# Layer-norm handoffs revised in a two-stream GCN/LSTM/attention kernel: VectorE statistics step and GpSimd centring step

A Trainium2 kernel in raw Bass, reviewed for correctness before it was run.

## The reference

~~~python
import numpy as np
import jax
import jax.numpy as jnp
def _softmax(x, axis=-1):
    return jax.nn.softmax(x, axis=axis)
def _gelu(x):
    return jax.nn.gelu(x, approximate=True)
def _silu(x):
    return jax.nn.silu(x)
def _sigmoid(x):
    return jax.nn.sigmoid(x)
def _layernorm(x, axis=-1, eps=1e-05):
    m = jnp.mean(x, axis=axis, keepdims=True)
    v = jnp.var(x, axis=axis, keepdims=True)
    return (x - m) / jnp.sqrt(v + eps)
def _scatter_add(tgt, idx, src, axis=0):
    return tgt.at[idx].add(src)
def _segment_sum(src, seg, n):
    return jax.ops.segment_sum(src, seg, n)
kernel_name = 'mk_adj_preln_d2_adj_r2_d6cfcb'
def setup_inputs(seed: int=0):
    np.random.seed(seed)
    _w = jnp.asarray
    def _rec_inputs():
        import jax
        import jax.numpy as jnp
        _gk = jax.random.key(seed)
        x = -0.000125 + 0.9999 * jax.random.normal(jax.random.fold_in(_gk, 1), (128, 128, 128), jnp.float32)
        _a = jax.random.bernoulli(jax.random.fold_in(_gk, 2), 0.03125, (128, 128))
        _a = jnp.logical_or(_a, jnp.swapaxes(_a, -1, -2))
        _a = jnp.logical_or(_a, jnp.eye(128, dtype=bool))
        _af = _a.astype(jnp.float32)
        _af = _af * jax.random.uniform(jax.random.fold_in(_gk, 3), (128, 128), jnp.float32, 0.05, 0.000488281)
        adj = _af
        return (x, adj)
    x, adj = _rec_inputs()
    def _L0_gnn_setup():
        import jax, jax.numpy as jnp
        import numpy as np
        B, T, D, H = (64, 1024, 128, 128)
        MAX_SKIP = 4
        def _lstm_last(Wih, Whh, bih, bhh, xs):
            N, _, Hd = xs.shape
            bias = bih + bhh
            def step(carry, x_t):
                h, c = carry
                g = x_t @ Wih.T + h @ Whh.T + bias
                i, f, gg, o = jnp.split(g, 4, axis=-1)
                c = jax.nn.sigmoid(f) * c + jax.nn.sigmoid(i) * jnp.tanh(gg)
                h = jax.nn.sigmoid(o) * jnp.tanh(c)
                return ((h, c), None)
            init = (jnp.zeros((N, Hd), xs.dtype), jnp.zeros((N, Hd), xs.dtype))
            (h_last, _), _ = jax.lax.scan(step, init, jnp.swapaxes(xs, 0, 1))
            return h_last
        key = jax.random.key(seed)
        ks = jax.random.split(key, 8)
        s = 0.05
        x = jax.random.normal(ks[0], (B, T, D), jnp.float32)
        adj = jax.random.uniform(ks[1], (T, T), jnp.float32) / T
        Wg0 = jax.random.normal(ks[2], (D, H), jnp.float32) * s
        bg0 = jnp.zeros((H,), jnp.float32)
        Wg1 = jax.random.normal(ks[3], (H, H), jnp.float32) * s
        bg1 = jnp.zeros((H,), jnp.float32)
        Wih = jax.random.normal(ks[4], (MAX_SKIP, 4 * H, H), jnp.float32) * s
        Whh = jax.random.normal(ks[5], (MAX_SKIP, 4 * H, H), jnp.float32) * s
        bih = jax.random.normal(ks[6], (MAX_SKIP, 4 * H), jnp.float32) * s
        bhh = jax.random.normal(ks[7], (MAX_SKIP, 4 * H), jnp.float32) * s
        return dict(x=x, adj=adj, Wg0=Wg0, bg0=bg0, Wg1=Wg1, bg1=bg1, Wih=Wih, Whh=Whh, bih=bih, bhh=bhh)
    _L0_gnn_all = _L0_gnn_setup()
    _L0_gnn_in = {k: v for k, v in _L0_gnn_all.items() if k in ('Wg0', 'bg0', 'Wg1', 'bg1', 'Wih', 'Whh', 'bih', 'bhh')}
    del _L0_gnn_all
    def _L1_gnn_setup():
        import jax, jax.numpy as jnp
        import numpy as np
        ALPHA = 0.2
        key = jax.random.key(seed)
        k1, k2, k3, k4 = jax.random.split(key, 4)
        B, N, Fin, Fout = (8, 1024, 128, 128)
        h = jax.random.normal(k1, (B, N, Fin), dtype=jnp.float32)
        adj = jax.random.randint(k2, (N, N), 0, 2).astype(jnp.float32)
        adj = jnp.maximum(adj, jnp.eye(N, dtype=jnp.float32))
        def xavier(k, shape, gain=1.414):
            fan_in, fan_out = (shape[0], shape[1])
            a = gain * np.sqrt(6.0 / (fan_in + fan_out))
            return jax.random.uniform(k, shape, dtype=jnp.float32, minval=-a, maxval=a)
        W = xavier(k3, (Fin, Fout))
        a = xavier(k4, (2 * Fout, 1))
        return {'h': h, 'adj_matrix': adj, 'W': W, 'a': a}
    _L1_gnn_all = _L1_gnn_setup()
    _L1_gnn_in = {k: v for k, v in _L1_gnn_all.items() if k in ('W', 'a')}
    del _L1_gnn_all
    return {'x': x, 'adj': adj, 'L0_gnn_Wg0': _L0_gnn_in['Wg0'], 'L0_gnn_bg0': _L0_gnn_in['bg0'], 'L0_gnn_Wg1': _L0_gnn_in['Wg1'], 'L0_gnn_bg1': _L0_gnn_in['bg1'], 'L0_gnn_Wih': _L0_gnn_in['Wih'], 'L0_gnn_Whh': _L0_gnn_in['Whh'], 'L0_gnn_bih': _L0_gnn_in['bih'], 'L0_gnn_bhh': _L0_gnn_in['bhh'], 'L1_gnn_W': _L1_gnn_in['W'], 'L1_gnn_a': _L1_gnn_in['a']}
def reference(x, adj, L0_gnn_Wg0, L0_gnn_bg0, L0_gnn_Wg1, L0_gnn_bg1, L0_gnn_Wih, L0_gnn_Whh, L0_gnn_bih, L0_gnn_bhh, L1_gnn_W, L1_gnn_a):
    import jax
    import jax.numpy as jnp
    def _L0_gnn_ref(x, adj, Wg0, bg0, Wg1, bg1, Wih, Whh, bih, bhh):
        import jax, jax.numpy as jnp
        import numpy as np
        B, T, D, H = (64, 1024, 128, 128)
        MAX_SKIP = 4
        def _lstm_last(Wih, Whh, bih, bhh, xs):
            N, _, Hd = xs.shape
            bias = bih + bhh
            def step(carry, x_t):
                h, c = carry
                g = x_t @ Wih.T + h @ Whh.T + bias
                i, f, gg, o = jnp.split(g, 4, axis=-1)
                c = jax.nn.sigmoid(f) * c + jax.nn.sigmoid(i) * jnp.tanh(gg)
                h = jax.nn.sigmoid(o) * jnp.tanh(c)
                return ((h, c), None)
            init = (jnp.zeros((N, Hd), xs.dtype), jnp.zeros((N, Hd), xs.dtype))
            (h_last, _), _ = jax.lax.scan(step, init, jnp.swapaxes(xs, 0, 1))
            return h_last
        h = jax.nn.relu(jnp.einsum('ts,bsh->bth', adj, x @ Wg0 + bg0))
        h = jax.nn.relu(jnp.einsum('ts,bsh->bth', adj, h @ Wg1 + bg1))
        Bv, Tv, Hd = h.shape
        for p in range(1, MAX_SKIP + 1):
            nw = Tv // p
            wins = h[:, :nw * p, :].reshape(Bv * nw, p, Hd)
            last = _lstm_last(Wih[p - 1], Whh[p - 1], bih[p - 1], bhh[p - 1], wins)
            idx = jnp.arange(nw) * p + (p - 1)
            h = h.at[:, idx, :].set(last.reshape(Bv, nw, Hd))
        return h
    def _L1_gnn_ref(h, adj_matrix, W, a):
        import jax, jax.numpy as jnp
        import numpy as np
        ALPHA = 0.2
        Fout = W.shape[1]
        Wh = jnp.einsum('bnf,fo->bno', h, W)
        a1, a2 = (a[:Fout, 0], a[Fout:, 0])
        s1 = Wh @ a1
        s2 = Wh @ a2
        e = s1[:, :, None] + s2[:, None, :]
        e = jnp.where(e >= 0, e, ALPHA * e)
        e = jnp.where(adj_matrix[None] == 0, -jnp.inf, e)
        attention = jax.nn.softmax(e, axis=-1)
        h_prime = jnp.einsum('bij,bjo->bio', attention, Wh)
        return h_prime
    h = jnp.maximum(_layernorm(x, axis=-1), 0.0)
    x = x + _L0_gnn_ref(h, adj, L0_gnn_Wg0, L0_gnn_bg0, L0_gnn_Wg1, L0_gnn_bg1, L0_gnn_Wih, L0_gnn_Whh, L0_gnn_bih, L0_gnn_bhh)
    h = jnp.maximum(_layernorm(x, axis=-1), 0.0)
    x = x + _L1_gnn_ref(h, adj, L1_gnn_W, L1_gnn_a)
    return x
_drawn_inputs = setup_inputs
def setup_inputs(seed=0):
    import zlib
    import numpy as np
    out = dict(_drawn_inputs(seed))
    spreads = {'L0_gnn_bg0': (0.0, 0.8), 'L0_gnn_bg1': (0.0, 0.8)}
    factors = {'L0_gnn_Wg0': 8.0,
     'L0_gnn_Wg1': 8.0,
     'L0_gnn_Wih': 8.0,
     'L0_gnn_Whh': 8.0,
     'L0_gnn_bih': 2.876,
     'L0_gnn_bhh': 2.872}
    for name, (base, spread) in spreads.items():
        noise = np.random.default_rng([zlib.crc32(name.encode()), seed]).standard_normal(out[name].shape)
        drawn = base * np.exp(spread * noise) if base else spread * noise
        out[name] = jnp.asarray(drawn.astype(out[name].dtype))
    for name, factor in factors.items():
        out[name] = (out[name] * factor).astype(out[name].dtype)
    return out
~~~

## The kernel before

This version failed with a data race:

~~~text
RaceCondition: Single-core race (core 0)
WRITE(hn_b) without proper synchronization with prior op READ(hn_b) which is PE instruction #3603, but this WRITE is only synchronized with PE instructions through #3602.
Prior Instruction I-3779 :  PE Matmult wait:S[dve_emptied_b]>=R[PE_tmp_3776] out=[dt.float32@ps0_b_set:[[512, 128], [1, 128]]] in=[dt.float32@ident_set:[[128, 128], [1, 128]], dt.float32@hn_b_set:[[1024, 128], [1, 128]]] start_tensor_calc=True stop_tensor_calc=True is_transpose=True tile_size=(128, 128) tile_position=(0, 0) 
Current Instruction I-306 :  PL TensorTensor out=[dt.float32@hn_b_set:[[1024, 128], [1, 1024]]] in=[dt.float32@XM_set:R[Pool_tmp_317][[16384, 128], [1, 1024]], dt.float32@mv_b_set:[[16, 128], [2, 8], [0, 128]]] op=AluOpType.subtract  update:S[centred_b]++1
Prior Instruction Traceback:
  File 
~~~

~~~python
import concourse.bass as bass
from concourse import mybir
from contextlib import ExitStack
fp32 = mybir.dt.float32
fp32r = mybir.dt.float32r
bf16 = mybir.dt.bfloat16
ALU = mybir.AluOpType
ACT = mybir.ActivationFunctionType
AX = mybir.AxisListType
P = 128
BATCHES = 128
EPS = 1e-5
ALPHA = 0.2
MASKED = -(2.0 ** 100)
STREAMS = 2
GB = 8
ROUNDS = BATCHES // (STREAMS * GB)
COLS = GB * P
BANK = 512
NBANK = 4
BB = BANK // P
GATES = 4
I, F, G, O = range(GATES)
MAX_SKIP = 4
STEPS = [(1, 0, 0), (1, 0, 1)] + [(p, k, None) for p in range(2, MAX_SKIP + 1) for k in range(p)]
NSTEP = len(STEPS)
def gates_of(step):
    return (I, G, O) if STEPS[step][1] == 0 else (I, G, F, O)
def width_of(step):
    p, _, half = STEPS[step]
    return GB // 2 * P if half is not None else GB * (P // p)
def _blocks():
    first, emptied_by = {}, []
    for stage, n, engine in (("U0", 2, "act"), ("H1", 2, "act"), ("M1", 2, "dve"), ("H2", 2, "dve")):
        first[stage] = len(emptied_by)
        emptied_by += [engine] * n
    for step in range(NSTEP):
        first[step] = len(emptied_by)
        emptied_by += ["act"] * len(gates_of(step))
    first["T"] = len(emptied_by)
    emptied_by += ["dve"] * 2
    return first, emptied_by
FIRST, EMPTIED_BY = _blocks()
NBLOCK = len(EMPTIED_BY)
ACT_BY = [EMPTIED_BY[:n + 1].count("act") for n in range(NBLOCK)]
DVE_BY = [EMPTIED_BY[:n + 1].count("dve") for n in range(NBLOCK)]
ACT_ALL, DVE_ALL = ACT_BY[-1], DVE_BY[-1]
FORGETS = [sum(STEPS[s][1] > 0 for s in range(n + 1)) for n in range(NSTEP)]
NFORGET = FORGETS[-1]
WX = P + 2
TRIPLES = [(0, 3), (3, 6), (6, 8)]
GAT_BLOCKS = {"T2": (0, 2), "WH": (2, 3), "S2": (5, 2), "PT": (7, 2), "OUT": (9, 3)}
GAT_NBLOCK = 12
def build(nc, x, adj, adjT, Wg0, bg0, Wg1, bg1, WihT, WhhT, bih, bhh, W, WT, a, out):
    ctx = ExitStack()
    with ctx:
        def sb(name, shape, dt=fp32):
            return ctx.enter_context(nc.sbuf_tensor(name, shape, dt))
        def sem(name):
            return ctx.enter_context(nc.semaphore(name))
        XM = sb("XM", [P, BATCHES * P])
        W_x_hi, W_x_lo, W_h_hi, W_h_lo = (sb(n, [P, MAX_SKIP * GATES * P], fp32r)
                                          for n in ("W_x_hi", "W_x_lo", "W_h_hi", "W_h_lo"))
        adjT_sb = sb("adjT_sb", [P, P])
        adj_sb = sb("adj_sb", [P, P])
        Wg0_sb = sb("Wg0_sb", [P, P])
        Wg1_sb = sb("Wg1_sb", [P, P])
        bg1_bc = sb("bg1_bc", [P, P])
        bias_ih = sb("bias_ih", [P, MAX_SKIP * GATES])
        bias_hh = sb("bias_hh", [P, MAX_SKIP * GATES])
        bias = sb("bias", [P, MAX_SKIP * GATES])
        ones = sb("ones", [P, P])
        ident = sb("ident", [P, P])
        ident16 = sb("ident16", [P, P], bf16)
        mask16 = sb("mask16", [P, P], bf16)
        W_ext = sb("W_ext", [P, WX])
        Wa2_bc = sb("Wa2_bc", [P, P])
        WT_sb = sb("WT_sb", [P, P])
        a_sb = sb("a_sb", [P, 2])
        neg_half = sb("neg_half", [P, GB])
        pick_hi = sb("pick_hi", [4, 2])
        pick_lo = sb("pick_lo", [4, 2])
        b0_raw = sb("b0_raw", [4, P])
        b0_parts = sb("b0_parts", [4, 2 * P], fp32r)
        b0_rows = sb("b0_rows", [4, P], fp32r)
        r_raw = sb("r_raw", [4, BANK])
        r_parts = sb("r_parts", [4, 2 * BANK], fp32r)
        r_rows = sb("r_rows", [4, BANK], fp32r)
        tmp_rows = sb("tmp_rows", [4, BANK])
        class Stream:
            pass
        streams = []
        for s in range(STREAMS):
            S = Stream()
            S.s = s
            c = "ab"[s]
            S.hn = sb("hn_" + c, [P, COLS])
            S.h1 = S.hn
            S.U = sb("U_" + c, [P, COLS])
            S.m1 = S.U
            S.h_hi = sb("h_hi_" + c, [P, COLS], fp32r)
            S.h_lo = sb("h_lo_" + c, [P, COLS], fp32r)
            S.H = sb("H_" + c, [P, COLS])
            S.gate = [sb(f"gates{j}_" + c, [P, GATES, BANK]) for j in range(2)]
            S.cell = [sb(f"cell{j}_" + c, [P, BANK]) for j in range(2)]
            S.t_hi = sb("t_hi_" + c, [P, BANK], fp32r)
            S.t_lo = sb("t_lo_" + c, [P, BANK], fp32r)
            S.stats = sb("stats_" + c, [P, GB, 6])
            S.mv = sb("mv_" + c, [P, GB, 2])
            S.var = sb("var_" + c, [P, GB])
            S.rstd = sb("rstd_" + c, [P, GB])
            S.top = sb("top_" + c, [P, GB])
            S.top2 = sb("top2_" + c, [P, GB])
            S.rsum = sb("rsum_" + c, [P, GB])
            S.ps = [ctx.enter_context(nc.psum_tensor(f"ps{j}_" + c, [P, BANK], fp32)) for j in range(NBANK)]
            for name in ("x_in", "mm_done", "act_emptied", "dve_emptied", "mixed", "cell_ready", "tanh_ready",
                         "forget_ready", "h_whole", "h_hi_ready", "h_split", "stats_ready", "moments_ready",
                         "var_ready", "rstd_ready", "centred", "hn_ready",
                         "scores_top", "scores_chain", "exp_ready", "scores_ready", "rsum_ready", "normed",
                         "x_out"):
                setattr_ = S.__dict__.__setitem__
                setattr_(name, sem(f"{name}_{c}"))
            S.hT = S.U
            S.WhX = S.gate[1][:, :, :].rearrange("p g n -> p (g n)")[:, 0:GB * WX].rearrange("p (b c) -> p b c", c=WX)
            S.prob = S.H
            S.PT = S.gate[0][:, 0:2, :].rearrange("p g n -> p (g n)")
            streams.append(S)
        A, B = streams
        consts_in = sem("consts_in")
        weights_in = [sem(f"weights_in{n}") for n in range(2)]
        fills = sem("fills")
        diag_ready = sem("diag_ready")
        weights_split = sem("weights_split")
        prep_mm = sem("prep_mm")
        prep_dve = sem("prep_dve")
        small = sem("small")
        ones_ready = sem("ones_ready")
        raw_x = [A.gate[0], B.gate[0]]
        CONSTS = 11 * 16
        def cols(S, g, n=COLS, at=0):
            start = (g * STREAMS + S.s) * COLS + at
            if isinstance(start, int):
                return XM[:, start:start + n]
            return XM[:, bass.ds(start, n)]
        def by_batch(ap, b=GB):
            return ap.rearrange("p (b c) -> p b c", b=b)
        def windows(buf, step):
            p, k, half = STEPS[step]
            if half is not None:
                return buf[:, half * BANK:(half + 1) * BANK]
            nw = P // p
            v = by_batch(buf[:, :])[:, :, 0:nw * p].rearrange("q b (w p) -> q b w p", p=p)
            return v[:, :, :, k]
        def tile(ap, step):
            n = width_of(step)
            if STEPS[step][2] is not None:
                return ap[:, 0:n]
            return ap[:, 0:n].rearrange("p (b w) -> p b w", b=GB)
        def bufs(step):
            return step % 2 if step < 2 else 0
        def pe_free(pe, S, g, n):
            if n < NBANK:
                pe.wait_ge(S.act_emptied, g * ACT_ALL)
                pe.wait_ge(S.dve_emptied, g * DVE_ALL)
            elif EMPTIED_BY[n - NBANK] == "act":
                pe.wait_ge(S.act_emptied, g * ACT_ALL + ACT_BY[n - NBANK])
            else:
                pe.wait_ge(S.dve_emptied, g * DVE_ALL + DVE_BY[n - NBANK])
        def pe_job(pe, S, g, job):
            mm = nc.tensor.matmul
            if job == "U0":
                pe.wait_ge(S.hn_ready, g + 1)
                for j in range(2):
                    n = FIRST["U0"] + j
                    pe_free(pe, S, g, n)
                    for b in range(BB):
                        c = (j * BB + b) * P
                        last = mm(S.ps[n % NBANK][:, b * P:(b + 1) * P], S.hn[:, c:c + P], adjT_sb[:, :],
                                  start=(b == 0), stop=True, skip_group_check=True)
                    last.then_inc(S.mm_done, 1)
            elif job == "H1":
                for j in range(2):
                    n = FIRST["H1"] + j
                    pe_free(pe, S, g, n)
                    pe.wait_ge(S.act_emptied, g * ACT_ALL + ACT_BY[FIRST["U0"] + j])
                    mm(S.ps[n % NBANK][:, :], Wg0_sb[:, :], S.U[:, j * BANK:(j + 1) * BANK], start=True, stop=False)
                    mm(S.ps[n % NBANK][:, :], b0_rows[:, :], r_rows[:, :], start=False, stop=True)\
                        .then_inc(S.mm_done, 1)
            elif job == "M1":
                for j in range(2):
                    n = FIRST["M1"] + j
                    pe_free(pe, S, g, n)
                    pe.wait_ge(S.act_emptied, g * ACT_ALL + ACT_BY[FIRST["H1"] + j])
                    for b in range(BB):
                        c = (j * BB + b) * P
                        last = mm(S.ps[n % NBANK][:, b * P:(b + 1) * P], S.h1[:, c:c + P], Wg1_sb[:, :],
                                  start=(b == 0), stop=True, skip_group_check=True)
                    last.then_inc(S.mm_done, 1)
            elif job == "H2":
                for j in range(2):
                    n = FIRST["H2"] + j
                    pe_free(pe, S, g, n)
                    pe.wait_ge(S.dve_emptied, g * DVE_ALL + DVE_BY[FIRST["M1"] + j])
                    for b in range(BB):
                        c = (j * BB + b) * P
                        last = mm(S.ps[n % NBANK][:, b * P:(b + 1) * P], S.m1[:, c:c + P], adjT_sb[:, :],
                                  start=(b == 0), stop=True, skip_group_check=True)
                    last.then_inc(S.mm_done, 1)
            elif job == "T":
                pe.wait_ge(S.h_whole, (g + 1) * NSTEP)
                for j in range(2):
                    n = FIRST["T"] + j
                    pe_free(pe, S, g, n)
                    for b in range(BB):
                        c = (j * BB + b) * P
                        last = nc.tensor.transpose(S.ps[n % NBANK][:, b * P:(b + 1) * P], S.H[:, c:c + P], ident[:, :])
                    last.then_inc(S.mm_done, 1)
            else:
                step = job
                p, k, half = STEPS[step]
                n0 = FIRST[step]
                w = width_of(step)
                gates = gates_of(step)
                if half is not None:
                    pe.wait_ge(S.dve_emptied, g * DVE_ALL + DVE_BY[FIRST["H2"] + half])
                elif k == 0:
                    pe.wait_ge(S.h_split, g * (NSTEP - 1) + step)
                x_hi, x_lo = windows(S.h_hi, step), windows(S.h_lo, step)
                for m, gate in enumerate(gates):
                    n = n0 + m
                    pe_free(pe, S, g, n)
                    ps = tile(S.ps[n % NBANK], step)
                    c = ((p - 1) * GATES + gate) * P
                    mm(ps, W_x_hi[:, c:c + P], x_hi, start=True, stop=False)
                    mm(ps, W_x_hi[:, c:c + P], x_lo, start=False, stop=False)
                    last = mm(ps, W_x_lo[:, c:c + P], x_hi, start=False, stop=(k == 0))
                    if k == 0:
                        last.then_inc(S.mm_done, 1)
                if k:
                    pe.wait_ge(S.h_split, g * (NSTEP - 1) + step)
                    for m, gate in enumerate(gates):
                        ps = tile(S.ps[(n0 + m) % NBANK], step)
                        c = ((p - 1) * GATES + gate) * P
                        h_hi, h_lo = tile(S.t_hi, step), tile(S.t_lo, step)
                        mm(ps, W_h_hi[:, c:c + P], h_hi, start=False, stop=False)
                        mm(ps, W_h_hi[:, c:c + P], h_lo, start=False, stop=False)
                        mm(ps, W_h_lo[:, c:c + P], h_hi, start=False, stop=True).then_inc(S.mm_done, 1)
        def act_job(act, S, g, job):
            done = g * NBLOCK
            def empty(n, out_ap, func, **kw):
                act.wait_ge(S.mm_done, done + n + 1)
                ps = S.ps[n % NBANK][:, :]
                nc.scalar.activation(out_ap, ps, func, **kw).then_inc(S.act_emptied, 1)
            if job == "U0":
                for j in range(2):
                    empty(FIRST["U0"] + j, S.U[:, j * BANK:(j + 1) * BANK], ACT.Copy)
            elif job == "H1":
                for j in range(2):
                    empty(FIRST["H1"] + j, S.h1[:, j * BANK:(j + 1) * BANK], ACT.Relu)
            elif job == "H2":
                for j in range(2):
                    n = FIRST["H2"] + j
                    act.wait_ge(S.mm_done, done + n + 1)
                    nc.scalar.activation(S.h_hi[:, j * BANK:(j + 1) * BANK], S.ps[n % NBANK][:, :], ACT.Relu)\
                        .then_inc(S.mixed, 1)
            elif isinstance(job, int):
                step = job
                p, k, half = STEPS[step]
                w = width_of(step)
                gate = S.gate[bufs(step)]
                if half is not None:
                    if half == 0:
                        act.wait_ge(S.h_whole, g * NSTEP)
                for m, q in enumerate(gates_of(step)):
                    n = FIRST[step] + m
                    act.wait_ge(S.mm_done, done + n + 1)
                    c = (p - 1) * GATES + q
                    nc.scalar.activation(gate[:, q, 0:w], S.ps[n % NBANK][:, 0:w],
                                         ACT.Tanh if q == G else ACT.Sigmoid,
                                         bias=bias[:, c:c + 1]).then_inc(S.act_emptied, 1)
                act.wait_ge(S.cell_ready, g * NSTEP + step + 1)
                nc.scalar.activation(gate[:, G, 0:w], S.cell[bufs(step)][:, 0:w], ACT.Tanh)\
                    .then_inc(S.tanh_ready, 1)
        def dve_norm(dve, S, g, x_from_dma):
            if x_from_dma:
                dve.wait_ge(S.x_in, (g + 1) * 16)
            for b in range(GB):
                last = nc.vector.bn_stats(S.stats[:, b, :], cols(S, g, P, b * P))
            last.then_inc(S.stats_ready, 1)
            dve.wait_ge(consts_in, CONSTS)
            dve.wait_ge(S.stats_ready, g + 1 + (0 if x_from_dma else ROUNDS))
            for b in range(GB):
                last = nc.vector.bn_aggr(S.mv[:, b, :], S.stats[:, b, :])
            last.then_inc(S.moments_ready, 1)
            dve.wait_ge(S.moments_ready, g + 1 + (0 if x_from_dma else ROUNDS))
            nc.vector.tensor_scalar(S.var[:, :], S.mv[:, :, 1], EPS, None, ALU.add).then_inc(S.var_ready, 1)
        def dve_norm_end(dve, S, g, x_from_dma):
            r = 0 if x_from_dma else ROUNDS
            dve.wait_ge(S.centred, g + 1 + r)
            dve.wait_ge(S.rstd_ready, g + 1 + r)
            nc.vector.scalar_tensor_tensor(by_batch(S.hn[:, :]), by_batch(S.hn[:, :]), 0.0,
                                           S.rstd[:, :].unsqueeze(2).to_broadcast([P, GB, P]),
                                           ALU.max, ALU.mult).then_inc(S.hn_ready, 1)
        def dve_job(dve, S, g, job):
            done = g * NBLOCK
            if job == "M1":
                for j in range(2):
                    n = FIRST["M1"] + j
                    dve.wait_ge(S.mm_done, done + n + 1)
                    nc.vector.tensor_tensor(by_batch(S.m1[:, j * BANK:(j + 1) * BANK], BB),
                                            by_batch(S.ps[n % NBANK][:, :], BB),
                                            bg1_bc[:, :].unsqueeze(1).to_broadcast([P, BB, P]), ALU.add)\
                        .then_inc(S.dve_emptied, 1)
            elif job == "H2":
                for j in range(2):
                    n = FIRST["H2"] + j
                    sl = slice(j * BANK, (j + 1) * BANK)
                    dve.wait_ge(S.mixed, g * 2 + j + 1)
                    nc.vector.scalar_tensor_tensor(S.h_lo[:, sl], S.ps[n % NBANK][:, :], 0.0,
                                                   S.h_hi[:, sl].bitcast(fp32), ALU.max, ALU.subtract)\
                        .then_inc(S.dve_emptied, 1)
            elif job == "T":
                for j in range(2):
                    n = FIRST["T"] + j
                    dve.wait_ge(S.mm_done, done + n + 1)
                    xs = cols(S, g, BANK, j * BANK)
                    nc.vector.tensor_tensor(xs, xs, S.ps[n % NBANK][:, :], ALU.add).then_inc(S.dve_emptied, 1)
            elif isinstance(job, int):
                step = job
                p, k, half = STEPS[step]
                w = width_of(step)
                gate = S.gate[bufs(step)]
                cell = S.cell[bufs(step)]
                n = FIRST[step]
                final = k == p - 1
                dve.wait_ge(S.act_emptied, g * ACT_ALL + ACT_BY[n + 1])
                if k == 0:
                    nc.vector.tensor_tensor(cell[:, 0:w], gate[:, I, 0:w], gate[:, G, 0:w], ALU.mult)\
                        .then_inc(S.cell_ready, 1)
                else:
                    nc.vector.tensor_tensor(gate[:, I, 0:w], gate[:, I, 0:w], gate[:, G, 0:w], ALU.mult)\
                        .then_inc(S.scores_chain, 1)
                    dve.wait_ge(S.scores_chain, g * NFORGET + FORGETS[step])
                    dve.wait_ge(S.forget_ready, g * NFORGET + FORGETS[step])
                    nc.vector.tensor_tensor(cell[:, 0:w], gate[:, I, 0:w], gate[:, F, 0:w], ALU.add)\
                        .then_inc(S.cell_ready, 1)
                dve.wait_ge(S.tanh_ready, g * NSTEP + step + 1)
                o, t = tile(gate[:, O, :], step), tile(gate[:, G, :], step)
                whole = windows(S.H, step) if final else o
                nc.vector.tensor_tensor(whole, o, t, ALU.mult).then_inc(S.h_whole, 1)
                if step == NSTEP - 1:
                    return
                hi = windows(S.h_hi, step) if final else tile(S.t_hi, step)
                lo = windows(S.h_lo, step) if final else tile(S.t_lo, step)
                dve.wait_ge(S.h_whole, g * NSTEP + step + 1)
                nc.vector.tensor_copy(hi, whole).then_inc(S.h_hi_ready, 1)
                dve.wait_ge(S.h_hi_ready, g * (NSTEP - 1) + step + 1)
                nc.vector.tensor_tensor(lo, whole, hi.bitcast(fp32), ALU.subtract).then_inc(S.h_split, 1)
        def pool_norm(pool, S, g, x_from_dma):
            r = 0 if x_from_dma else ROUNDS
            pool.wait_ge(S.moments_ready, g + 1 + r)
            nc.gpsimd.tensor_tensor(by_batch(S.hn[:, :]), by_batch(cols(S, g)),
                                    S.mv[:, :, 0:1].to_broadcast([P, GB, P]), ALU.subtract).then_inc(S.centred, 1)
            pool.wait_ge(S.var_ready, g + 1 + r)
            nc.gpsimd.tensor_tensor(S.rstd[:, :], S.var[:, :], neg_half[:, :], ALU.pow).then_inc(S.rstd_ready, 1)
        def pool_job(pool, S, g, job):
            if isinstance(job, int) and STEPS[job][1] > 0:
                step = job
                w = width_of(step)
                gate = S.gate[bufs(step)]
                pool.wait_ge(S.act_emptied, g * ACT_ALL + ACT_BY[FIRST[step] + 2])
                nc.gpsimd.tensor_tensor(gate[:, F, 0:w], gate[:, F, 0:w], S.cell[bufs(step)][:, 0:w], ALU.mult)\
                    .then_inc(S.forget_ready, 1)
        FRONT = ["U0", "H1", "M1", "H2", 0, 1, 2, 3]
        BACK = list(range(4, NSTEP)) + ["T"]
        NORM_AT = 1
        def rounds(eng, job, norm=None, norm_end=None):
            if norm:
                norm(eng, B, 0, True)
                norm_end and norm_end(eng, B, 0, True)
                norm(eng, A, 0, True)
                norm_end and norm_end(eng, A, 0, True)
            for j in FRONT:
                job(eng, B, 0, j)
            def one(g, more):
                for n, (ja, jb) in enumerate(zip(FRONT, BACK)):
                    job(eng, A, g, ja)
                    job(eng, B, g, jb)
                    if more and norm and n == NORM_AT:
                        norm(eng, B, g + 1, True)
                    if more and norm_end and n == NORM_AT + 2:
                        norm_end(eng, B, g + 1, True)
                for n, ja in enumerate(BACK):
                    job(eng, A, g, ja)
                    if more:
                        job(eng, B, g + 1, FRONT[n])
                        if norm and n == NORM_AT:
                            norm(eng, A, g + 1, True)
                        if norm_end and n == NORM_AT + 2:
                            norm_end(eng, A, g + 1, True)
            with eng.Fori(0, ROUNDS - 1) as g:
                one(g, True)
            one(ROUNDS - 1, False)
        MM0, ACT0, DVE0 = ROUNDS * NBLOCK, ROUNDS * ACT_ALL, ROUNDS * DVE_ALL
        GA = {"T2": 2, "WH": 5, "PT": 7}
        GD = {"S2": 2, "OUT": 5}
        def gat_free(pe, S, g, n):
            m = n - NBANK
            if m < 0:
                pe.wait_ge(S.act_emptied, ACT0 + g * 7)
                pe.wait_ge(S.dve_emptied, DVE0 + g * 5)
            elif m < 5:
                pe.wait_ge(S.act_emptied, ACT0 + g * 7 + m + 1)
            elif m < 7:
                pe.wait_ge(S.dve_emptied, DVE0 + g * 5 + m - 4)
            else:
                pe.wait_ge(S.act_emptied, ACT0 + g * 7 + m - 1)
        def pe_gat(pe, S, g, stage):
            mm = nc.tensor.matmul
            n0, count = GAT_BLOCKS[stage]
            if stage == "T2":
                pe.wait_ge(S.hn_ready, ROUNDS + g + 1)
            elif stage == "WH" or stage == "S2":
                pe.wait_ge(S.act_emptied, ACT0 + g * 7 + 2)
            elif stage == "PT":
                pe.wait_ge(S.exp_ready, g + 1)
            else:
                pe.wait_ge(S.act_emptied, ACT0 + g * 7 + 7)
            for j in range(count):
                n = n0 + j
                gat_free(pe, S, g, n)
                ps = S.ps[n % NBANK]
                if stage in ("T2", "PT"):
                    src = S.hn if stage == "T2" else S.prob
                    for b in range(BB):
                        c = (j * BB + b) * P
                        last = nc.tensor.transpose(ps[:, b * P:(b + 1) * P], src[:, c:c + P], ident[:, :])
                elif stage == "S2":
                    mm(ps[:, :], Wa2_bc[:, :], S.hT[:, j * BANK:(j + 1) * BANK], start=True, stop=False)
                    last = mm(ps[:, :].rearrange("p (b c) -> p b c", b=BB), ident16[:, :],
                              mask16[:, :].unsqueeze(1).to_broadcast([P, BB, P]), start=False, stop=True)
                else:
                    lo, hi = TRIPLES[j]
                    for b in range(lo, hi):
                        dst = ps[:, (b - lo) * WX:(b - lo + 1) * WX]
                        if stage == "WH":
                            last = mm(dst, S.hT[:, b * P:(b + 1) * P], W_ext[:, :],
                                      start=(b == lo), stop=True, skip_group_check=True)
                        else:
                            last = mm(dst, S.PT[:, b * P:(b + 1) * P], S.WhX[:, b, :],
                                      start=(b == lo), stop=True, skip_group_check=True)
                last.then_inc(S.mm_done, 1)
        def act_gat(act, S, g, stage):
            n0, count = GAT_BLOCKS[stage]
            if stage in ("T2", "PT"):
                dst = S.hT if stage == "T2" else S.PT
                for j in range(count):
                    n = n0 + j
                    act.wait_ge(S.mm_done, MM0 + g * GAT_NBLOCK + n + 1)
                    nc.scalar.activation(dst[:, j * BANK:(j + 1) * BANK], S.ps[n % NBANK][:, :], ACT.Copy)\
                        .then_inc(S.act_emptied, 1)
            elif stage == "WH":
                for j in range(count):
                    n = n0 + j
                    lo, hi = TRIPLES[j]
                    act.wait_ge(S.mm_done, MM0 + g * GAT_NBLOCK + n + 1)
                    src = S.ps[n % NBANK][:, 0:(hi - lo) * WX].rearrange("p (b c) -> p b c", c=WX)
                    nc.scalar.activation(S.WhX[:, lo:hi, 0:P + 1], src[:, :, 0:P + 1], ACT.Copy)\
                        .then_inc(S.act_emptied, 1)
            elif stage == "S2":
                act.wait_ge(S.scores_ready, g + 1)
                nc.scalar.activation(S.prob[:, :], S.prob[:, :], ACT.Exp).then_inc(S.exp_ready, 1)
        def dve_gat(dve, S, g, stage):
            n0, count = GAT_BLOCKS[stage]
            if stage == "S2":
                s1 = S.WhX[:, :, P]
                for j in range(count):
                    n = n0 + j
                    dve.wait_ge(S.mm_done, MM0 + g * GAT_NBLOCK + n + 1)
                    last = nc.vector.reduce_max(S.top[:, j * BB:(j + 1) * BB],
                                                by_batch(S.ps[n % NBANK][:, :], BB), AX.X)
                last.then_inc(S.scores_top, 1)
                dve.wait_ge(S.act_emptied, ACT0 + g * 7 + 5)
                for j in range(count):
                    n = n0 + j
                    nc.vector.tensor_tensor(by_batch(S.prob[:, j * BANK:(j + 1) * BANK], BB),
                                            by_batch(S.ps[n % NBANK][:, :], BB),
                                            S.WhX[:, j * BB:(j + 1) * BB, P:P + 1].to_broadcast([P, BB, P]), ALU.add)\
                        .then_inc(S.dve_emptied, 1)
                dve.wait_ge(S.scores_top, g * 3 + 1)
                nc.vector.tensor_tensor(S.top[:, :], S.top[:, :], s1, ALU.add).then_inc(S.scores_top, 1)
                dve.wait_ge(S.scores_top, g * 3 + 2)
                nc.vector.scalar_tensor_tensor(S.top2[:, :], S.top[:, :], ALPHA, S.top[:, :], ALU.mult, ALU.max)\
                    .then_inc(S.scores_top, 1)
                dve.wait_ge(S.dve_emptied, DVE0 + g * 5 + 2)
                nc.vector.scalar_tensor_tensor(S.prob[:, :], S.prob[:, :], ALPHA, S.prob[:, :], ALU.mult, ALU.max)\
                    .then_inc(S.rsum_ready, 1)
            elif stage == "OUT":
                for j in range(count):
                    n = n0 + j
                    lo, hi = TRIPLES[j]
                    dve.wait_ge(S.mm_done, MM0 + g * GAT_NBLOCK + n + 1)
                    src = S.ps[n % NBANK][:, 0:(hi - lo) * WX].rearrange("p (b c) -> p b c", c=WX)
                    nc.vector.reciprocal(S.rsum[:, lo:hi], src[:, :, P + 1]).then_inc(S.normed, 1)
                    dve.wait_ge(S.normed, g * 3 + j + 1)
                    for b in range(lo, hi):
                        xs = cols(S, g, P, b * P)
                        last = nc.vector.scalar_tensor_tensor(xs, src[:, b - lo, 0:P], S.rsum[:, b:b + 1], xs,
                                                              ALU.mult, ALU.add)
                    last.then_inc(S.dve_emptied, 1)
        def pool_gat(pool, S, g, stage):
            if stage == "S2":
                pool.wait_ge(S.rsum_ready, g + 1)
                pool.wait_ge(S.scores_top, g * 3 + 3)
                nc.gpsimd.tensor_tensor(by_batch(S.prob[:, :]), by_batch(S.prob[:, :]),
                                        S.top2[:, :].unsqueeze(2).to_broadcast([P, GB, P]), ALU.subtract)\
                    .then_inc(S.scores_ready, 1)
        GAT_STAGES = ["T2", "WH", "S2", "PT", "OUT"]
        def attention(eng, job, norm=None, norm_end=None):
            if norm:
                for S in (B, A):
                    norm(eng, S, 0, False)
                    norm_end and norm_end(eng, S, 0, False)
            def one(g, more):
                for stage in GAT_STAGES:
                    for S in (B, A):
                        job(eng, S, g, stage)
                        if more and norm and stage == "WH":
                            norm(eng, S, g + 1, False)
                        if more and norm_end and stage == "S2":
                            norm_end(eng, S, g + 1, False)
            with eng.Fori(0, ROUNDS - 1) as g:
                one(g, True)
            one(ROUNDS - 1, False)
        block = ctx.enter_context(nc.Block())
        @block.sync
        def _(sp):
            x_v = x.rearrange("b t d -> t b d")
            out_v = out.rearrange("b t d -> t b d")
            def load_x(S, g):
                if not (isinstance(g, int) and g == 0):
                    sp.wait_ge(S.x_in, g * 16)
                sp.dma_start(by_batch(cols(S, g)), x_v[:, bass.ds((g * STREAMS + S.s) * GB, GB), :])\
                    .then_inc(S.x_in, 16)
            sp.dma_start(adjT_sb[:, :], adjT).then_inc(consts_in, 16)
            load_x(B, 0)
            sp.dma_start(b0_raw[:, :], bg0.unsqueeze(0).to_broadcast([4, P])).then_inc(consts_in, 16)
            sp.dma_start(Wg0_sb[:, :], Wg0).then_inc(consts_in, 16)
            sp.dma_start(Wg1_sb[:, :], Wg1).then_inc(consts_in, 16)
            sp.dma_start(bg1_bc[:, :], bg1.unsqueeze(0).to_broadcast([P, P])).then_inc(consts_in, 16)
            sp.dma_start(bias_ih[:, :], bih).then_inc(consts_in, 16)
            sp.dma_start(bias_hh[:, :], bhh).then_inc(consts_in, 16)
            sp.dma_start(W_ext[:, 0:P], W).then_inc(consts_in, 16)
            sp.dma_start(WT_sb[:, :], WT).then_inc(consts_in, 16)
            sp.dma_start(a_sb[:, :], a).then_inc(consts_in, 16)
            sp.dma_start(adj_sb[:, :], adj).then_inc(consts_in, 16)
            sp.dma_start(raw_x[0][:, :, :].rearrange("p g n -> p (g n)"), WihT).then_inc(weights_in[0], 16)
            sp.dma_start(raw_x[1][:, :, :].rearrange("p g n -> p (g n)"), WhhT).then_inc(weights_in[1], 16)
            load_x(A, 0)
            with sp.Fori(1, ROUNDS) as g:
                for S in (B, A):
                    load_x(S, g)
            with sp.Fori(0, ROUNDS) as g:
                for S in (B, A):
                    sp.wait_ge(S.dve_emptied, DVE0 + (g + 1) * 5)
                    sp.dma_start(out_v[:, bass.ds((g * STREAMS + S.s) * GB, GB), :], by_batch(cols(S, g)))\
                        .then_inc(S.x_out, 16)
            for S in (B, A):
                sp.wait_ge(S.x_out, 16 * ROUNDS)
        @block.gpsimd
        def _(pool):
            pool.memset(neg_half[:, :], -0.5).then_inc(fills, 1)
            pool.memset(ones[:, :], 1.0).then_inc(fills, 1)
            pool.memset(ident[:, :], 0.0).then_inc(fills, 1)
            pool.memset(W_ext[:, P + 1:WX], 0.0).then_inc(fills, 1)
            pool.memset(pick_hi[:, :], 0.0).then_inc(fills, 1)
            pool.wait_ge(fills, 5)
            pool.affine_select(out=ident[:, :], in_=ident[:, :], compare_op=ALU.not_equal, fill=1.0, base=0,
                               pattern=[[-1, P]], channel_multiplier=1).then_inc(diag_ready, 1)
            pool.affine_select(out=pick_hi[:, 0:1], in_=pick_hi[:, 0:1], compare_op=ALU.is_ge, fill=1.0, base=-2,
                               pattern=[[0, 1]], channel_multiplier=1).then_inc(diag_ready, 1)
            pool.wait_ge(diag_ready, 2)
            pool.affine_select(out=pick_hi[:, 1:2], in_=pick_hi[:, 1:2], compare_op=ALU.not_equal, fill=1.0, base=0,
                               pattern=[[0, 1]], channel_multiplier=1).then_inc(diag_ready, 1)
            pool.wait_ge(diag_ready, 3)
            pool.affine_select(out=pick_hi[:, 1:2], in_=pick_hi[:, 1:2], compare_op=ALU.not_equal, fill=1.0, base=-2,
                               pattern=[[0, 1]], channel_multiplier=1).then_inc(diag_ready, 1)
            rounds(pool, pool_job, norm=pool_norm)
            for S in (B, A):
                pool.wait_ge(S.h_whole, ROUNDS * NSTEP)
                pool.memset(S.WhX[:, :, P + 1:WX], 1.0).then_inc(ones_ready, 1)
            attention(pool, pool_gat, norm=pool_norm)
        @block.scalar
        def _(act):
            for n, (hi, raw) in enumerate(((W_x_hi, raw_x[0]), (W_h_hi, raw_x[1]))):
                act.wait_ge(weights_in[n], 16)
                nc.scalar.activation(hi[:, :], raw[:, :, :].rearrange("p g n -> p (g n)"), ACT.Copy)\
                    .then_inc(weights_split, 1)
            act.wait_ge(prep_dve, 2)
            rounds(act, act_job)
            attention(act, act_gat)
        @block.vector
        def _(dve):
            links = [0]
            def link(ins):
                links[0] += 1
                ins.then_inc(small, 1)
                dve.wait_ge(small, links[0])
            dve.wait_ge(consts_in, CONSTS)
            dve.wait_ge(diag_ready, 4)
            link(nc.vector.tensor_copy(ident16[:, :], ident[:, :]))
            link(nc.vector.tensor_scalar(mask16[:, :], adj_sb[:, :], 0.0, MASKED, ALU.is_equal, ALU.mult))
            link(nc.vector.tensor_tensor(bias[:, :], bias_ih[:, :], bias_hh[:, :], ALU.add))
            dve.wait_ge(prep_mm, 1)
            link(nc.vector.tensor_copy(r_raw[:, :], A.ps[0][0:4, :]))
            link(nc.vector.tensor_copy(W_ext[:, P:P + 1], A.ps[1][:, 0:1]))
            link(nc.vector.tensor_copy(Wa2_bc[:, :], A.ps[1][:, 1:2].to_broadcast([P, P])))
            link(nc.vector.tensor_scalar(pick_lo[:, :], pick_hi[:, :], -1.0, 1.0, ALU.mult, ALU.add))
            for raw, parts, rows, c, w in ((b0_raw, b0_parts, b0_rows, 0, P), (r_raw, r_parts, r_rows, 1, BANK)):
                link(nc.vector.tensor_copy(parts[:, 0:w], raw[:, :]))
                link(nc.vector.tensor_tensor(parts[:, w:2 * w], raw[:, :], parts[:, 0:w].bitcast(fp32), ALU.subtract))
                link(nc.vector.tensor_scalar(tmp_rows[:, 0:w], parts[:, 0:w].bitcast(fp32), pick_hi[:, c:c + 1], None,
                                             ALU.mult))
                link(nc.vector.scalar_tensor_tensor(rows[:, :], parts[:, w:2 * w].bitcast(fp32), pick_lo[:, c:c + 1],
                                                    tmp_rows[:, 0:w], ALU.mult, ALU.add))
            for n, (hi, lo, raw) in enumerate(((W_x_hi, W_x_lo, raw_x[0]), (W_h_hi, W_h_lo, raw_x[1]))):
                dve.wait_ge(weights_split, n + 1)
                nc.vector.tensor_tensor(lo[:, :], raw[:, :, :].rearrange("p g n -> p (g n)"), hi[:, :].bitcast(fp32),
                                        ALU.subtract).then_inc(prep_dve, 1)
            rounds(dve, dve_job, dve_norm, dve_norm_end)
            attention(dve, dve_gat, dve_norm, dve_norm_end)
        @block.tensor
        def _(pe):
            pe.wait_ge(consts_in, CONSTS)
            pe.wait_ge(fills, 5)
            nc.tensor.matmul(A.ps[0][0:4, :].rearrange("p (b c) -> p b c", b=BB), ones[:, 0:4],
                             adjT_sb[:, :].unsqueeze(1).to_broadcast([P, BB, P]), start=True, stop=True)
            nc.tensor.matmul(A.ps[1][:, 0:2], WT_sb[:, :], a_sb[:, :], start=True, stop=True).then_inc(prep_mm, 1)
            pe.wait_ge(prep_dve, 2)
            pe.wait_ge(diag_ready, 1)
            rounds(pe, pe_job)
            pe.wait_ge(ones_ready, 2)
            attention(pe, pe_gat)
def kernel(**inputs):
    import numpy as np
    import concourse.bacc as bacc
    from concourse.bass_utils import run_bass_kernel_spmd
    def get(name):
        return np.asarray(inputs[name])
    nc = bacc.Bacc("TRN2", target_bir_lowering=False, num_devices=1)
    laid = {
        "x": get("x"),
        "adj": get("adj"), "adjT": get("adj").T,
        "Wg0": get("L0_gnn_Wg0"), "bg0": get("L0_gnn_bg0"),
        "Wg1": get("L0_gnn_Wg1"), "bg1": get("L0_gnn_bg1"),
        "WihT": get("L0_gnn_Wih").transpose(2, 0, 1).reshape(P, -1),
        "WhhT": get("L0_gnn_Whh").transpose(2, 0, 1).reshape(P, -1),
        "bih": get("L0_gnn_bih").reshape(-1, P).T,
        "bhh": get("L0_gnn_bhh").reshape(-1, P).T,
        "W": get("L1_gnn_W"), "WT": get("L1_gnn_W").T,
        "a": get("L1_gnn_a").reshape(2, P).T,
    }
    arrays, args = {}, []
    for name, v in laid.items():
        v = np.ascontiguousarray(v)
        arrays["in_" + name] = v
        args.append(nc.dram_tensor("in_" + name, v.shape, mybir.dt.from_np(v.dtype), kind="ExternalInput").ap())
    args.append(nc.dram_tensor("out_x", (BATCHES, P, P), fp32, kind="ExternalOutput").ap())
    build(nc, *args)
    r = run_bass_kernel_spmd(nc, [arrays], core_ids=[0])
    return r.results[0]["out_x"]
~~~

## The change

The change targets the reported hazard on `hn`. Before GpSimd centres the next attention group into `hn`, it now waits until ScalarE has emptied the two PSUM blocks holding the previous group's transposes of `hn`. In the norm's statistics step, a VectorE drain replaces the `stats_ready` semaphore between `bn_stats` and `bn_aggr`. A repeated wait on the constants is also dropped.

~~~diff
--- before.py
+++ after.py
@@ -113,9 +113,9 @@
             S.top2 = sb("top2_" + c, [P, GB])
             S.rsum = sb("rsum_" + c, [P, GB])
             S.ps = [ctx.enter_context(nc.psum_tensor(f"ps{j}_" + c, [P, BANK], fp32)) for j in range(NBANK)]
             for name in ("x_in", "mm_done", "act_emptied", "dve_emptied", "mixed", "cell_ready", "tanh_ready",
-                         "forget_ready", "h_whole", "h_hi_ready", "h_split", "stats_ready", "moments_ready",
+                         "forget_ready", "h_whole", "h_hi_ready", "h_split", "moments_ready",
                          "var_ready", "rstd_ready", "centred", "hn_ready",
                          "scores_top", "scores_chain", "exp_ready", "scores_ready", "rsum_ready", "normed",
                          "x_out"):
                 setattr_ = S.__dict__.__setitem__
@@ -284,12 +284,10 @@
         def dve_norm(dve, S, g, x_from_dma):
             if x_from_dma:
                 dve.wait_ge(S.x_in, (g + 1) * 16)
             for b in range(GB):
-                last = nc.vector.bn_stats(S.stats[:, b, :], cols(S, g, P, b * P))
-            last.then_inc(S.stats_ready, 1)
-            dve.wait_ge(consts_in, CONSTS)
-            dve.wait_ge(S.stats_ready, g + 1 + (0 if x_from_dma else ROUNDS))
+                nc.vector.bn_stats(S.stats[:, b, :], cols(S, g, P, b * P))
+            dve.drain()
             for b in range(GB):
                 last = nc.vector.bn_aggr(S.mv[:, b, :], S.stats[:, b, :])
             last.then_inc(S.moments_ready, 1)
             dve.wait_ge(S.moments_ready, g + 1 + (0 if x_from_dma else ROUNDS))
@@ -358,8 +356,10 @@
                 nc.vector.tensor_tensor(lo, whole, hi.bitcast(fp32), ALU.subtract).then_inc(S.h_split, 1)
         def pool_norm(pool, S, g, x_from_dma):
             r = 0 if x_from_dma else ROUNDS
             pool.wait_ge(S.moments_ready, g + 1 + r)
+            if not x_from_dma and not (isinstance(g, int) and g == 0):
+                pool.wait_ge(S.act_emptied, ACT0 + (g - 1) * 7 + 2)
             nc.gpsimd.tensor_tensor(by_batch(S.hn[:, :]), by_batch(cols(S, g)),
                                     S.mv[:, :, 0:1].to_broadcast([P, GB, P]), ALU.subtract).then_inc(S.centred, 1)
             pool.wait_ge(S.var_ready, g + 1 + r)
             nc.gpsimd.tensor_tensor(S.rstd[:, :], S.var[:, :], neg_half[:, :], ALU.pow).then_inc(S.rstd_ready, 1)
~~~

## The check

The check is the build for the chip, then a run in the instruction-level simulator with its race detector on. The run must end, and the outputs must be finite and agree with the reference within bounds. The ways it can end:

A. it passes
B. a data race: two accesses to the same memory (SBUF, PSUM or DRAM) that nothing orders, a PSUM bank conflict among them
C. a semaphore race: a wait that different increments can meet, or an increment or clear that is not ordered with a wait and can change what the wait sees
D. deadlock or hang: instructions wait on each other for ever, whether the build finds the cycle, the simulator stops, or the run times out
E. NaN or inf turns up in an output or on the way
F. wrong values: finite, but they differ from the reference by more than the check allows
G. a read of memory that was never written or still holds another tile's data, or an access out of bounds
H. the build refuses the kernel: no space, an operand or instruction that the hardware rules do not allow, or a check of the builder such as low-precision accumulation
I. the chip stops the program with an error

## The review, before the run

**What the old failure proves.** PE matmuls and transposes per stream and round are 36 for U0, H1, M1, H2 and T, plus 189 for the LSTM steps, so 225. Sixteen stream-rounds plus two preparation matmuls give 3602. PE #3603 is therefore the first T2 transpose of attention group 0, stream B. The race detector had already accepted the whole of `rounds`; what follows in `attention` is unproven.

**`hn` in attention.** GpSimd writes it in `pool_norm`, VectorE rewrites it in `dve_norm_end`, and PE reads it only in T2.
- For the norm of group g, the new line waits for `ACT0 + (g - 1) * 7 + 2`.
- ScalarE adds seven per group: T2 2, WH 3, PT 2. The wait therefore ends with the second T2 copy of group g-1.
- That copy waited on `mm_done`, raised by the last of four transposes in block 1, so all eight reads are covered.
- `dve_norm_end` inherits this through `centred`, and the next T2 waits `hn_ready >= ROUNDS + g + 1`.
- Group 0 skips the wait, but GpSimd is already past `h_whole` and `moments_ready`.
- The symbolic call passes loop variable + 1, so `g - 1` is never negative.

**New deadlock?** GpSimd reaches this wait after WH of the same stream. ScalarE's T2 copy needs PE T2, which needs `hn_ready` for the current group and the previous group's emptied counts. None of these depends on the next group's norm. Safe.

**Drain.** `stats` is written by eight `bn_stats` and read by eight `bn_aggr` on the same engine. The PSUM page of the Trainium skill says a drain waits for the engine to go fully idle, which closes this read-after-write. Reuse of `stats` in the next norm is ordered by the kept `moments_ready` wait. The risk is that the race detector does not credit a drain; this place deserves the least trust.

**Dropped `consts_in` wait.** The vector block already starts with `dve.wait_ge(consts_in, CONSTS)`, so nothing is lost. No reference to `stats_ready` remains.

**`mv`, `var`, `rstd`.** VectorE rewrites `mv` and `var` only after the previous `dve_norm_end` waited on `centred` and `rstd_ready`. GpSimd rewrites `rstd` after `moments_ready`, which follows VectorE's last read. Safe.

**PSUM in attention.** Blocks 0–11 rotate over four banks per stream.
- Blocks 4–8 reuse banks after ScalarE counts 1–5.
- Blocks 9 and 10 reuse them after VectorE counts 1 and 2.
- Block 11 reuses its bank after ScalarE count 6.
- Blocks 0–3 wait for all 7 and 5 of the previous group.

Every count matches the reader that empties the bank. WH and OUT use at most 390 of 512 columns, with `start` only on the first matmul, so later disjoint columns overwrite.

**Reused SBUF.**
- `hT`, `WhX`, `prob` and `PT` are rewritten only after an `mm_done` of a later PE job, which covers the old PE reads.
- `top` and `top2` are released through `scores_ready`, exp, PE and then OUT.
- `rsum` is released through `dve_emptied` and the next T2.
- `scores_top` counts three per group, `normed` three, `rsum_ready` one; all waits agree.
- Output DMAs wait for all five VectorE releases, and the final `x_out` wait is for the full total.

**Uninitialised data.** `WhX` has 129 columns from ScalarE and one from the GpSimd memset, guarded by `ones_ready >= 2`. `W_ext` is filled by a DMA, a VectorE copy and a memset.

**Values.**
- U0 gives (adj·h)ᵀ. The four `b0_rows`/`r_rows` rows form every hi/lo product of bias and row sum.
- Window indices and gate offsets match the reference.
- LeakyReLU is monotone, so `top2` is the row maximum. The diagonal is non-zero, so no row is fully masked and no denominator is zero.
- The column of ones supplies the softmax sum.

**Build.** One semaphore fewer per stream; the wait is the same kind of register expression used elsewhere, with one subtraction.

Chances: A 79%, B 11%, C 1%, D 2%, E 1%, F 3%, G 1%, H 2%, I 0%.

Forecast: A

## The result

The version passed the check.

## Why

**The failing pair is now ordered.** The old report pairs a GpSimd subtract writing `hn_b` with a PE transpose reading it. T2 is the only stage that transposes `hn`.

The count agrees. 16 stream-rounds of 225 matmuls and transposes, plus two in preparation, make 3602. PE #3603 is therefore T2's first transpose for stream B, group 0.

`dve_gat` has no branch for T2 or WH, so nothing tied its `moments_ready` for group 1 to PE's T2 of group 0. GpSimd followed that semaphore and could overwrite `hn` early.

The new line is `pool.wait_ge(S.act_emptied, ACT0 + (g - 1) * 7 + 2)`.
- `ACT_ALL` is 43, so `ACT0` is 344. The waits for groups 1 to 7 are 346, 353, and so on to 388.
- ScalarE raises the count seven times per group: T2 twice, WH three times, PT twice. 346 is the second T2 copy of group 0.
- That copy waited on `mm_done`, raised by `last.then_inc(S.mm_done, 1)` on the last transpose of its block. PE completes matmuls in order, so all eight reads are covered.

Two slips would break it (both not run).
- `+ 1` would cover only the first four transposes and leave the other four open.
- `g * 7` would deadlock. In code order, GpSimd's centring of group g comes before PE's T2 of that group, and ScalarE's copy comes after it. GpSimd would wait for the copy, the copy for T2, T2 for `hn_ready`, and `hn_ready` for `centred`, which GpSimd has not yet raised.

**Group 0 needs no such wait.** T2 has not yet read `hn` in that stream. The earlier run had also passed both group-0 centrings: they come before the flagged write in GpSimd's program.

**VectorE's later write.** `dve_norm_end` rewrites `hn` in place after `dve.wait_ge(S.centred, g + 1 + r)`, so it inherits the order. The next T2 waits for `hn_ready`.

**The drain.** Eight `bn_stats` write `stats` and eight `bn_aggr` read it, with only `dve.drain()` between them. The next group's `bn_stats` is held by the kept `moments_ready` wait. The run passed with the detector on, so this form is accepted. Leaving out both drain and semaphore was not run, so the pass does not tell a credited drain from a same-engine pair that the detector never tests.

**The dropped constants wait.** VectorE's program already opens with `dve.wait_ge(consts_in, CONSTS)`, so the wait inside the norm added no order.

**The rest of attention.** The old run stopped near its start, so this pass is the first evidence for the bank rotation, the `scores_top` and `normed` counts, the reuse of `WhX`, `prob` and `PT`, and the output DMAs. The counts in the review agree with it.

**Not settled.** The wait and the drain came in one change, and neither was run alone. The wait is tied to the cure by the report, which names `hn_b` and not `stats`. How close the values came to their bounds is not shown.

## On a chip

The pass leaves open whether the explicit drain alone makes `stats` visible to `bn_aggr` on silicon: the PSUM page of the Trainium skill says a drain waits for the engine to go fully idle, while its VectorE page reports stale same-engine reads between two consecutive operations with no semaphore, despite the automatic flush after each. That report does not cover an explicit drain instruction, and here seven other operations also stand between each `bn_stats` and its `bn_aggr`. It also leaves open how the ScalarE table functions and fp32r matmuls round on the chip; no chip run is shown.

## The review in hindsight

The forecast of A was right. The deciding step was to place the old failure by counting to 3602 and then to price the new wait: "ScalarE adds seven per group: T2 2, WH 3, PT 2", which makes `+ 2` the second T2 copy and covers all eight transposes. It also followed the wait backwards for a cycle and found none.

One statement is right but must be read narrowly. "The race detector had already accepted the whole of `rounds`" holds for the old code, but `dve_norm` runs inside `rounds` and was changed, so its drain was unproven there as well. The review treated the drain separately and named it as the least trusted place, so the conclusion did not suffer.

## What to carry to other kernels

When one engine prefetches into a buffer that another engine still reads, find the semaphore that carries the last read and check that the writer's wait reaches it; a signal from a third engine proves nothing about the read unless that engine had waited for the read to finish, directly or through a chain of other engines' waits, as ScalarE's copies had here and VectorE's `moments_ready` had not. Work the wait out in numbers per trip: how many increments a group makes, which increment follows the last read, and whether the index means the previous group or the current one. After a race report, count instructions to see which phases the run had reached, and treat everything later, and every changed line, as untested.
